# A change to a kernel

A Trainium2 kernel in Tile. Each change is traced through the code before it is run; then its result is given, and at the end why.

## The inputs

From the reference program:

~~~python
kernel_name = 'mk_seq_preln_d4_jaxref_r8_3be235'
~~~

The reference program's inputs, by name, type and shape:

~~~text
L0_attn_x: float32 [2, 1024, 128]
L0_attn_ln_g: float32 [128]
L0_attn_ln_b: float32 [128]
L0_attn_W_in: float32 [128, 512]
L0_attn_conv_w: float32 [256, 4]
L0_attn_conv_b: float32 [256]
L0_attn_W_xp: float32 [256, 40]
L0_attn_W_dt: float32 [8, 256]
L0_attn_b_dt: float32 [256]
L0_attn_A_log: float32 [256, 16]
L0_attn_D_param: float32 [256]
L0_attn_W_out: float32 [256, 128]
L0_attn_res_scale: float32 [1]
L0_ffn_wg: float32 [32, 128]
L0_ffn_w1: float32 [32, 128, 128]
L0_ffn_w2: float32 [32, 128, 128]
L0_ffn_w3: float32 [32, 128, 128]
L0_ffn_sw1: float32 [128, 128]
L0_ffn_sw2: float32 [128, 128]
L0_ffn_sw3: float32 [128, 128]
L1_attn_wq: float32 [128, 128]
L1_attn_w_down: float32 [128, 64]
L1_attn_wk_up: float32 [64, 128]
L1_attn_wv_up: float32 [64, 128]
L1_attn_wo: float32 [128, 128]
L1_ffn_router_w: float32 [128, 8]
L1_ffn_router_b: float32 [8]
L1_ffn_w1: float32 [8, 128, 512]
L1_ffn_b1: float32 [8, 512]
L1_ffn_w2: float32 [8, 512, 128]
L1_ffn_b2: float32 [8, 128]
L1_ffn_ow1: float32 [128, 512]
L1_ffn_ob1: float32 [512]
L1_ffn_ow2: float32 [512, 128]
L1_ffn_ob2: float32 [128]
L2_attn_Wq: float32 [128, 128]
L2_attn_Wk: float32 [128, 128]
L2_attn_Wv: float32 [128, 128]
L2_attn_Wo: float32 [128, 128]
L2_ffn_weight: float32 [128, 128]
L2_ffn_alpha: float32 [1]
L2_ffn_bias: float32 [128]
L3_attn_qkv_w: float32 [128, 384]
L3_attn_qkv_b: float32 [384]
L3_attn_qn_scale: float32 [8]
L3_attn_qn_bias: float32 [8]
L3_attn_kn_scale: float32 [8]
L3_attn_kn_bias: float32 [8]
L3_attn_ttt_gate: float32 [128, 512]
L3_attn_ttt_val: float32 [128, 512]
L3_attn_ttt_proj: float32 [512, 128]
L3_attn_proj_w: float32 [128, 128]
L3_attn_proj_b: float32 [128]
L3_ffn_router_w: float32 [7, 128]
L3_ffn_w_gate: float32 [7, 128, 512]
L3_ffn_w_up: float32 [7, 128, 512]
L3_ffn_w_down: float32 [7, 512, 128]
L3_ffn_sw_gate: float32 [1, 128, 512]
L3_ffn_sw_up: float32 [1, 128, 512]
L3_ffn_sw_down: float32 [1, 512, 128]
~~~

## The kernel

This version passes the check below. Parts that the changes do not touch are left out, as marked.

~~~python
from contextlib import ExitStack
import numpy as np
import concourse.bass as bass
import concourse.tile as tile
from concourse import mybir
from concourse.ap import dram_disjoint_views
F32 = mybir.dt.float32
BF16 = mybir.dt.bfloat16
I32 = mybir.dt.int32
AF = mybir.ActivationFunctionType
ALU = mybir.AluOpType
AX = mybir.AxisListType
# ... lines 13 to 18 left out
B = 2
L = 1024
TPB = L // P
CH = 512
# ... lines 23 to 42 left out
def _constants():
# ... lines 44 to 57 left out
    ang = np.outer(np.arange(L, dtype=np.float32), inv).astype(np.float32)
# ... lines 59 to 70 left out
class Room:
    def __init__(self, ap):
        self.ap, self.at, self.made = ap, 0, {}
    def tile(self, shape, dtype, tag=None, name=None, **kw):
        n = int(np.prod(shape[1:]))
        if tag not in self.made:
            assert self.at + n <= self.ap.shape[1], (tag, self.at, n)
            self.made[tag] = self.at, n
            self.at += n
        at, m = self.made[tag]
        assert m == n, tag
        v = self.ap[0 : shape[0], at : at + n]
        if dtype != F32:
            v = v.bitcast(dtype)
        if len(shape) == 2:
            return v
        names = "abc"[: len(shape) - 1]
        return v.rearrange(f"p ({' '.join(names)}) -> p {' '.join(names)}", **dict(zip(names, shape[1:])))
class Route:
    E, CAP, K, HB = 32, 320, 4, NT // 2
    W = D + 2 * K + 1
    def __init__(self, net, pool, keep, h):
# ... lines 93 to 107 left out
        s = slice(h * self.HB, (h + 1) * self.HB)
        self.nc.vector.tensor_copy(self.xf[:, :, self.W - 1 : self.W], net.tok[:, s].unsqueeze(2))
    def tile(self, tag, *shape):
        return self.pool.tile([P, self.HB, *shape], F32, tag=tag, name=tag)
# ... lines 112 to 123 left out
    def apply(self, x):
# ... lines 125 to 129 left out
        for i in range(self.HB):
            src, out = self.half(x)[:, i, :], self.xf[:, i, 0:D]
            if i % 2:
                nc.vector.tensor_scalar(out, src, mv[:, i, 0:1], r[:, i : i + 1], ALU.subtract, ALU.mult)
            else:
                nc.scalar.activation(out, src, AF.Identity, bias=m[:, i : i + 1], scale=r[:, i : i + 1])
# ... lines 136 to 227 left out
class Net:
# ... lines 229 to 231 left out
    def pool(self, ctx, name, bufs=1, **kw):
        return ctx.enter_context(self.tc.tile_pool(name=name, bufs=bufs, **kw))
    def psum(self, ctx, name, bufs=1):
        return self.pool(ctx, name, bufs, space=PSUM)
# ... lines 236 to 246 left out
    def row(self, pool, src, width, tag):
        t = pool.tile([P, width], F32, tag=tag, name=tag)
        self.nc.sync.dma_start(t, src.partition_broadcast(P))
# ... lines 250 to 259 left out
    def ln_stats(self, x, tiles, g):
        nc = self.nc
        st, mv, rstd = tiles
        s = slice(4 * g, 4 * g + 4)
# ... lines 264 to 269 left out
    def ln_apply(self, x, out, tiles, g):
        nc = self.nc
        st, mv, rstd = tiles
        s = slice(4 * g, 4 * g + 4)
# ... lines 274 to 288 left out
        tiles = self.ln_tiles(pool, tag)
        for g in range(NT // 4):
            self.ln_group(x, out, tiles, g)
    def transpose_tokens(self, src, dst, ps, tag="tp"):
        for g in range(NT // 4):
            t = ps.tile([P, CH], F32, tag=tag, name=tag)
            for j in range(4):
                self.tr(t[:, j * P : (j + 1) * P], src[:, 4 * g + j, :])
            self.evac(dst[:, g * CH : (g + 1) * CH], t)
    def softmax(self, src, out, G, pool):
        nc = self.nc
        mx = pool.tile([P, NT], F32, tag="smx", name="smx")
        nc.vector.tensor_reduce(mx, src, AX.X, ALU.max)
        nc.vector.tensor_tensor(out, src, mx.unsqueeze(2).to_broadcast([P, NT, G]), ALU.subtract)
# ... lines 303 to 355 left out
    def setup(self):
# ... lines 357 to 363 left out
        at = 0
        for n, w in _CONST_COLS[:-2]:
            setattr(self, n, tab[:, at : at + w])
            at += w
# ... lines 368 to 375 left out
        self.dram = self.pool(self.ctx, "dram", space=DRAM)
        self.none = self.dram.tile([3, 4 * L], BF16, name="none", tag="none")
# ... lines 378 to 380 left out
    def rows(self):
        self.xe0 = self.dram.tile([32 * 320, 137], F32, name="xe0", tag="xe0")
        self.oe0 = self.dram.tile([4 * N + 1, D], F32, name="oe0", tag="oe0")
        self.xe1 = self.dram.tile([8 * 160, D], F32, name="xe1", tag="xe1")
        self.oe1 = self.dram.tile([8 * 160 + 1, D], F32, name="oe1", tag="oe1")
        self.xe3 = self.dram.tile([38 * P, 133], F32, name="xe3", tag="xe3")
        self.oe3 = self.dram.tile([2 * N + 1, D], F32, name="oe3", tag="oe3")
# ... lines 388 to 428 left out
    def mamba(self, weights, route=None, ins=None):
# ... lines 430 to 432 left out
        G = L // CH
# ... lines 434 to 449 left out
        lw = keep.tile([P, 2, L], F32, tag="lw", name="lw")
        cd = self.dram.tile([NS, N], F32, name="cd", tag="cd")
        with first as ctx2:
# ... lines 453 to 456 left out
            xnT = pa.tile([P, B, L + 3], F32, tag="xnT", name="xnT")
            up = pa.tile([P, B, L + 3], F32, tag="up", name="up")
# ... lines 459 to 462 left out
            both = [(b, hf) for b in range(B) for hf in range(2)]
            def cols(b, g):
                return slice(b * L + g * CH, b * L + (g + 1) * CH)
# ... lines 466 to 468 left out
            cv = pa.tile([P, B, L], F32, tag="cv", name="cv")
            def moments(g):
                s = slice(4 * g, 4 * g + 4)
# ... lines 472 to 499 left out
            with tc.manual_schedule(engines={mybir.EngineType.PE, mybir.EngineType.Activation}):
# ... lines 501 to 509 left out
                for b in range(B):
# ... lines 511 to 517 left out
                for b in range(B):
# ... lines 519 to 524 left out
                    nc.vector.tensor_scalar(
                        v, up[:, b, 0:L], conv[:, 0:1], vecs[:, 0, 1:2], ALU.mult, ALU.add
                    )
                    for k in range(1, 4):
                        nc.vector.scalar_tensor_tensor(
                            v, up[:, b, k : k + L], conv[:, k : k + 1], v, ALU.mult, ALU.add
# ... lines 531 to 540 left out
                def steps(b, hf):
                    t = ps2.tile([P, L], F32, tag="dt", name="dt")
# ... lines 543 to 549 left out
                    e = es[b, hf] = pa.tile([P, L], F32, tag=f"e{b}{hf}", name="e")
                    nc.scalar.activation(e, t, AF.Abs, bias=bias)
                    nc.vector.tensor_scalar(dt[:, hf, b * L : (b + 1) * L], t, bias, 0.0, ALU.add, ALU.max)
                for b in range(B):
# ... lines 554 to 560 left out
                    nc.scalar.activation(u2[:, 1, b * L : (b + 1) * L], cv[:, b, :], AF.Silu)
# ... lines 562 to 572 left out
                for b in range(B):
# ... lines 574 to 578 left out
                    tok = slice(b * L, (b + 1) * L)
                    nc.sync.dma_start(cd[:, tok], cb[0:NS, tok])
                    t = ps.tile([P, TPB, NS], F32, tag="a", name="bt")
                    for i in range(TPB):
                        o = b * L + i * P
# ... lines 584 to 593 left out
                for b, hf in both:
                    tok = slice(b * L, (b + 1) * L)
# ... lines 596 to 608 left out
        with ExitStack() as ctx2:
# ... lines 610 to 612 left out
            units = [(b, n + m, hf) for b in range(B) for n in range(0, NS, 2) for hf in range(2) for m in range(2)]
            made, carried, tags = {}, {}, {}
            ys = {}
            states = [(b, n) for b in range(B) for n in range(NS)]
            def scale(k, half):
                b, n = states[k]
                if half == 0:
                    c = sc.tile([P, L], F32, tag="c", name="c")
                    nc.sync.dma_start(c, cd[n, b * L : (b + 1) * L].partition_broadcast(P))
# ... lines 622 to 629 left out
            def make(u):
                b, n, hf = units[u]
                dBT, c = tags[b, n]
                dA = sc.tile([P, L], F32, tag="dA", name="dA")
                nc.scalar.activation(dA, dt[:, hf, b * L : (b + 1) * L], AF.Exp, scale=am[:, hf, n : n + 1])
                t = ps_b.tile([P, L], F32, tag="b", name="dBu")
# ... lines 636 to 641 left out
            def carry(u):
                dA, t, c = made.pop(u)
                h = sc.tile([P, L], F32, tag="h", name="h")
                nc.vector.tensor_tensor_scan(h, dA, t, 0.0, ALU.mult, ALU.add)
                hc = sc.tile([P, L], F32, tag="hc", name="hc", bufs=2)
                nc.gpsimd.tensor_tensor(hc, h, c, ALU.mult)
                carried[u] = hc
            def add(u):
                b, n, hf = units[u]
                if n == 0:
                    ys[hf] = ps_y.tile([P, L], F32, tag=f"y{hf}", name=f"y{hf}")
                hc = carried.pop(u)
                for g in range(G):
                    s = slice(g * CH, (g + 1) * CH)
                    self.mm(ys[hf][:, s], self.ident, hc[:, s], start=n == 0, stop=n == NS - 1)
            def close(b, hf):
                tok = slice(b * L, (b + 1) * L)
                yt = sc.tile([P, L], F32, tag="h", name="yt")
# ... lines 660 to 663 left out
            def project(b, g):
                o = ps_b.tile([P, 4, D], F32, tag="b", name="o")
                for i in range(4):
                    for hf in range(2):
                        at = b * L + (4 * g + i) * P
                        self.mm(
                            o[:, i, :], zs[:, hf, at : at + P], w_out[:, hf, :],
                            start=hf == 0, stop=hf == 1,
                        )
                s = slice(b * TPB + 4 * g, b * TPB + 4 * g + 4)
# ... lines 674 to 679 left out
            def ring():
                return ps_b.tile([P, L], F32, tag="b", name="ring")
# ... lines 682 to 703 left out
            with tc.manual_schedule(engines={eng.PE, eng.Activation, eng.Pool}):
# ... lines 705 to 708 left out
                for u in range(len(units)):
# ... lines 710 to 716 left out
                    for f in after.get(u, ()):
# ... lines 718 to 730 left out
    def moe0(self, first, ins, begin_next=None):
# ... lines 732 to 737 left out
        with ExitStack() as ctx:
# ... lines 739 to 755 left out
            def shared(g):
                xfT = (first, second)[g // 2].xfT
                s = slice(g % 2 * CH, (g % 2 + 1) * CH)
# ... lines 759 to 768 left out
                s = slice(4 * g, 4 * g + 4)
                nc.vector.tensor_tensor(x[:, s, :], x[:, s, :], o, ALU.add)
            pairs = {}
            def take(q):
# ... lines 773 to 775 left out
                ta = ps.tile([P, CH], F32, tag="o", name="ta")
                tb = ps.tile([P, CH], F32, tag="o2", name="tb")[:, 0:P]
                for j in range(4):
                    self.tr(ta[:, j * P : (j + 1) * P], xe[:, j, 0:D])
                self.tr(tb, xe[:, 4, 0:D])
                nc.scalar.copy(xeT[:, 0:512], ta)
# ... lines 782 to 786 left out
                dst = wk.tile([P, 5], I32, tag="dst", name="dst", bufs=5)
# ... lines 788 to 796 left out
                nc.vector.tensor_scalar(dst, row, float(4 * N), None, ALU.min)
                pairs[q] = [xeT, w, dst]
            def into(q):
                xeT = pairs[q][0]
                hT = wk.tile([P, 640], F32, tag="hT", name="hT")
                for m in range(2):
                    e = 2 * q + m
                    s = slice(m * CAP, (m + 1) * CAP)
# ... lines 805 to 811 left out
            def out_of(q):
                hT, w, dst = pairs.pop(q)
# ... lines 814 to 827 left out
                for j in range(5):
                    nc.gpsimd.indirect_dma_start(
                        out=outs[5 * q + j],
                        out_offset=bass.IndirectOffsetOnAxis(ap=dst[:, j : j + 1], axis=0),
# ... lines 832 to 870 left out
            for g in range(NCHUNK):
                s = slice(4 * g, 4 * g + 4)
# ... lines 873 to 877 left out
    def attn1_begin(self, ctx, after=None):
        nc, a = self.nc, self.a
        po = self.pool(ctx, "a_one", side="right")
        wo = po.tile([P, D], F32, tag="wo", name="wo")
        nc.sync.dma_start(wo, a["L1_attn_wo"])
        sets = []
        fixed = po.tile([7, 2, P], BF16, tag="fixed", name="fixed")
        if after is not None:
            nc.gpsimd.tensor_copy(fixed[0:1, :, 0:1], after.unsqueeze(1).to_broadcast([1, 2, 1]))
        nc.vector.tensor_copy(fixed[:, 0, :], self.rowq[0:7, :])
        nc.vector.tensor_copy(fixed[:, 1, :], self.rowk[0:7, :])
        for n in range(3):
            s = []
            for k, m in enumerate("qk"):
                t = po.tile([P, 4, L], BF16, tag=f"{m}s{n}", name=f"{m}s")
                nc.sync.dma_start(
                    t[72:79].rearrange("p j (i t) -> p (j i) t", t=P),
                    fixed[:, k : k + 1, :].to_broadcast([7, 4 * TPB, P]),
                )
                s.append(t)
            sets.append(s)
        stacks = self.stacks("a")
        nc.sync.dma_start(self.none.rearrange("r (p n) -> (r p) n", p=16), self.nought)
        wq = po.tile([P, 2, D], F32, tag="wq", name="wq")
        nc.sync.dma_start(wq[:, 0, :], a["L1_attn_wq"])
        wd = po.tile([P, 64], F32, tag="wd", name="wd")
        nc.sync.dma_start(wd, a["L1_attn_w_down"])
        wk = po.tile([64, 2, D], F32, tag="wk", name="wk")
        nc.sync.dma_start(wk[:, 0, :], a["L1_attn_wk_up"])
        wv = po.tile([64, D], F32, tag="wv", name="wv")
        nc.sync.dma_start(wv, a["L1_attn_wv_up"])
        cs = po.tile([P, 2, L], F32, tag="cs", name="cs")
        nc.scalar.dma_start(cs.rearrange("p k l -> p (k l)"), a["consts"][:, TAB : TAB + 2 * L])
        for w in (wq, wk):
            v = w.rearrange("p s (c t) -> p s c t", t=2)
            nc.gpsimd.tensor_copy(v[:, 1, :, 0], v[:, 0, :, 1])
            nc.gpsimd.tensor_copy(v[:, 1, :, 1], v[:, 0, :, 0])
        return wo, sets, stacks, wq, wd, wk, wv, cs
    def attn1(self, ctx, begun, load_next=None):
        nc, tc, x = self.nc, self.tc, self.x
        H, HD = 16, 8
        scale = float(1.0 / np.sqrt(np.float32(HD)))
        wo, sets, stacks, wq, wd, wk, wv, cs = begun
        pv = self.pool(ctx, "a_v", side="right")
# ... lines 922 to 929 stand in the diff
        with ExitStack() as ctx2:
            pl = self.pool(ctx2, "a_l", side="right")
            pt = self.pool(ctx2, "a_t", bufs=2, side="right")
            ps = self.psum(ctx2, "a_ps", bufs=6)
            h = pl.tile([P, NT, D], F32, tag="h", name="h")
            hT = pl.tile([P, N], F32, tag="hT", name="hT")
            latT = pl.tile([64, N], F32, tag="latT", name="latT")
            self.layernorm(x, h, pl, "l")
            self.transpose_tokens(h, hT, ps, "a")
            for g in range(NCHUNK):
                s = slice(g * CH, (g + 1) * CH)
                t = ps.tile([P, CH], F32, tag="a", name="lat")
                self.mm(t[:64, :], wd, hT[:, s])
                self.evac(latT[:, s], t[:64, :])
            for g in range(NCHUNK):
                s = slice(g * CH, (g + 1) * CH)
                l = slice(g % 2 * CH, (g % 2 + 1) * CH)
                for m, (w, src) in enumerate(((wq, hT), (wk, latT))):
                    rot = []
                    for k in range(2):
                        t = ps.tile([P, CH], F32, tag="a", name="qk")
                        self.mm(t, w[:, k, :], src[:, s])
                        r = pt.tile([P, CH], F32, tag=f"r{k}", name="r")
                        nc.vector.tensor_tensor(r, t, cs[:, k, l], ALU.mult)
# ... lines 954 to 961 stand in the diff
                    self.mm(t, latT[:, n * P : (n + 1) * P], wv)
                    nc.scalar.copy(
                        vs[n // TPB][:, n % TPB, :, 0:HD], t.rearrange("p (h c) -> p h c", h=H)
                    )
        pw = self.pool(ctx, "a_w", bufs=2, side="right")
        ps_m = self.psum(ctx, "a_m", bufs=2)
        ps_s = self.psum(ctx, "a_s", bufs=3)
        ps_o = self.psum(ctx, "a_o")
        o = ps_o.tile([P, CH], F32, tag="o", name="o")
        nc.vector.memset(o, 0.0)
        later = []
        placed = set()
        def maxima(u, half):
            qs, ks = sets[u % 3]
            nm = pn.tile([P, 4, 4], F32, tag="nm", name="nm")
            if half:
                nm2 = pn.tile([P, 4, 4, 2], F32, tag="nm2", name="nm2")
            for i in range(4 * half, 4 * half + 4):
                lo, nk = i * P, (i + 1) * P
                for c in range(0, nk, CH):
                    e = min(c + CH, nk)
                    m = min(e, lo)
                    for pr in range(2):
                        s = ps_m.tile([P, 2, CH], F32, tag="m", name="s")
                        for jj in range(2):
                            j = 2 * pr + jj
                            for r, f, l in ((75, c, m), (79, max(c, lo), e)):
                                if l > f:
                                    self.mm(s[:, jj, f - c : l - c], qs[:r, j, lo:nk], ks[:r, j, f:l])
                        js = slice(2 * pr, 2 * pr + 2)
                        if half:
                            nc.vector.tensor_reduce(nm2[:, js, i % 4, c // CH], s[:, :, : e - c], AX.X, ALU.max)
                        else:
                            nc.vector.tensor_reduce(
                                nm[:, js, i % 4], s[:, :, : e - c], AX.X, ALU.max, negate=True
                            )
                        yield 0.2 + 2 * (e - c) / 960
            if half:
                nc.vector.tensor_reduce(nm, nm2, AX.X, ALU.max, negate=True)
            nb = pn.tile([P, 3, 4, 4], BF16, tag="nb", name="nb")
            nr = pn.tile([P, 4, 4], F32, tag="nr", name="nr")
            nc.gpsimd.tensor_copy(nb[:, 0], nm)
# ... lines 1004 to 1006 left out
            def place():
# ... lines 1008 to 1016 left out
                placed.add((u, half))
            later.append([5, place])
        outs = {}
        def attend(u, qc):
            b, g = u // 4, u % 4
            qs, ks = sets[u % 3]
            if (b, qc) not in outs:
                outs[b, qc] = pw.tile([P, 4, CH], F32, tag=f"oS{qc}", name="oS")
            last = 4 * qc + 3
            def values(kb, at, p):
                for j in range(4):
                    self.mm(
                        o[32 * j : 32 * j + HD + 1, at:], vs[b][:, kb, 4 * g + j, :],
                        p[:, j, : CH - at], start=kb == 0, stop=kb == last,
                    )
            waiting = None
            for kb in range(last + 1):
                at = max(0, kb * P - qc * CH)
                w = CH - at
                q0 = qc * CH + at
                d = P if kb >= 4 * qc else 0
                kk = slice(kb * P, (kb + 1) * P)
                p = pw.tile([P, 4, CH], F32, tag="p", name="p", bufs=3)
                for pr in (1, 0):
                    ss = [ps_s.tile([P, CH], F32, tag="s", name="sT") for _ in range(2)]
                    for jj in range(2):
                        j = 2 * pr + jj
                        for r, f, l in ((79, 0, d), (75, d, w)):
                            if l > f:
                                self.mm(ss[jj][:, f:l], ks[:r, j, kk], qs[:r, j, q0 + f : q0 + l])
                    for jj in range(2):
                        nc.scalar.activation(p[:, 2 * pr + jj, :w], ss[jj][:, :w], AF.Exp, scale=scale)
                    yield 0.3 + 2 * w / 1200
                if waiting is not None:
                    values(*waiting)
                waiting = (kb, at, p)
            def end(waiting=waiting, oS=outs[b, qc]):
                values(*waiting)
                nc.scalar.copy(oS[:, g, :], o)
                if pieces:
                    pieces.pop(0)(oS[0:1, g, 0:1])
                if g == 3:
                    self.outputs(oS, wo, b * TPB + 4 * qc, pw, ps_s, later)
            later.append([1, end])
        pieces = []
        if load_next is not None:
            self.loaded, piece = load_next()
            pieces = [lambda after, e=e: piece(e, after) for e in range(8)]
        with tc.manual_schedule(engines={mybir.EngineType.PE}):
            units = [(u, half if u < 7 else 1 - half) for u in range(8) for half in range(2)]
# ... lines 1067 to 1074 stand in the diff
        hi, mid, lo = parts = [pool.tile([P, CH], BF16, tag=f"part{c}", name="part", bufs=4) for c in range(3)]
        r = pool.tile([P, CH], F32, tag="rest", name="rest")
        nc.scalar.copy(hi, v)
# ... lines 1078 to 1098 stand in the diff
            while later and later[0][0] <= 0:
                later.pop(0)[1]()
        while A:
# ... lines 1102 to 1109 stand in the diff
                if c is None:
                    ready[m] = tm + 7.0
                    M.pop(0)
                else:
                    tm += c
            elif can_a:
                if (u, part) not in ga:
                    ga[u, part] = attend(u, part)
                    ta = max(ta, ready[u, part])
                c = next(ga[u, part], None)
                if c is None:
# ... lines 1121 to 1126 stand in the diff
        while later:
            tick()
    def outputs(self, o, wo, n, pw, ps, later):
        steps = [self.project1(o[:, :, i * P : (i + 1) * P], wo, n + i, pw, ps) for i in range(4)]
        for k in range(6):
            for i in range(4):
                if 0 <= k - i < 3:
                    later.append([len(later) + 1, steps[i][k - i]])
    def project1(self, o, wo, n, pw, ps):
        nc, x = self.nc, self.x
        st = {}
        def first():
            t = ps.tile([P, 4, P], F32, tag="s", name="ot")
            for g in range(4):
                self.tr(t[:, g, :], o[:, g, :])
            th = t.rearrange("p g (j c) -> p (g j) c", j=4)
            rs = pw.tile([P, 16], F32, tag="rs", name="rs")
            nc.vector.reciprocal(rs, th[:, :, 8])
            st["os"] = pw.tile([P, 16, 8], F32, tag="os", name="os", bufs=3)
            nc.vector.tensor_tensor(
                st["os"], th[:, :, 0:8], rs.unsqueeze(2).to_broadcast([P, 16, 8]), ALU.mult
            )
        def second():
            t = ps.tile([P, 4, P], F32, tag="s", name="oT")
            self.tr(t[:, 0, :], st["os"].rearrange("p h d -> p (h d)"))
            st["oT"] = pw.tile([P, P], F32, tag="oT", name="oT", bufs=3)
            nc.scalar.copy(st["oT"], t[:, 0, :])
        def third():
            t = ps.tile([P, 4, P], F32, tag="s", name="pr")
            self.mm(t[:, 0, :], st["oT"], wo)
            nc.vector.tensor_tensor(x[:, n, :], x[:, n, :], t[:, 0, :], ALU.add)
        return first, second, third
    def load_moe1(self):
        nc, a = self.nc, self.a
        t = self.big()
        w1 = t[:, 0:4096].rearrange("p (e h) -> p e h", e=8)
        w2 = t[:, 4096:8192].rearrange("p (e c d) -> p e c d", e=8, c=4)
        def piece(e, after=None):
            for k, (w, src) in enumerate((
                (w1[:, e], a["L1_ffn_w1"][e]),
                (w2[:, e], a["L1_ffn_w2"][e].rearrange("(c p) d -> p c d", p=P)),
            )):
                if after is not None:
                    at = 4096 * k + CH * e
                    nc.gpsimd.tensor_copy(t[0:1, at : at + 1], after)
                nc.sync.dma_start(w, src)
# ... lines 1173 to 1270 left out
                for c in range(4):
                    self.mm(oa, hT[:, c, 0:128], w2[:, e, c, :], start=c == 0, stop=c == 3)
                for c in range(4):
                    self.mm(ob, hT[:, c, 128:160], w2[:, e, c, :], start=c == 0, stop=c == 3)
                oe = wk.tile([P, 2, D], F32, tag="oe", name="oe")
                be = b2[:, e * D : (e + 1) * D]
                nc.vector.tensor_tensor(oe[:, 0, :], oa, be, ALU.add)
                nc.vector.tensor_tensor(oe[:32, 1, :], ob, be[:32], ALU.add)
                nc.sync.dma_start(self.oe1[e * CAP : e * CAP + 128, :], oe[:, 0, :])
                nc.sync.dma_start(self.oe1[e * CAP + 128 : (e + 1) * CAP, :], oe[:32, 1, :])
            for i in range(NT):
                gt = wk.tile([P, D], F32, tag="gt", name="gt", bufs=4)
                nc.gpsimd.indirect_dma_start(
                    out=gt,
                    out_offset=None,
                    in_=self.oe1,
                    in_offset=bass.IndirectOffsetOnAxis(ap=idx[:, i : i + 1], axis=0),
                )
                nc.vector.tensor_tensor(x[:, i, :], x[:, i, :], gt, ALU.add)
    def attn2(self):
        nc, a, x, tc = self.nc, self.a, self.x, self.tc
        H, HD, KW = 16, 8, 192
        scale = float(1.0 / HD**0.5)
        with ExitStack() as ctx:
            po = self.pool(ctx, "b_one")
            wT = po.tile([P, 4, D], F32, tag="wT", name="wT")
            maskq = po.tile([P, 3, KW], BF16, tag="maskq", name="maskq")
            nc.vector.tensor_copy(maskq, self.bandq.unsqueeze(1).to_broadcast([P, 3, KW]))
            nc.vector.memset(maskq[:, 0, 0:64], NEG)
            maskk = po.tile([P, 2, KW], BF16, tag="maskk", name="maskk")
            nc.vector.tensor_copy(maskk, self.bandk.unsqueeze(1).to_broadcast([P, 2, KW]))
            vs = [po.tile([P, TPB, H, HD + 1], F32, tag=f"v{b}", name="v") for b in range(B)]
            for t in vs:
                nc.gpsimd.memset(t[:, :, :, HD : HD + 1], 1.0)
            sets = []
            fixed = po.tile([3, P], BF16, tag="fixed", name="fixed")
            nc.vector.tensor_copy(fixed, self.rowk[0:3, :])
            for n in range(3):
                s = [po.tile([P, 4, L], BF16, tag=f"{m}s{n}", name=f"{m}s") for m in "qk"]
                nc.sync.dma_start(
                    s[1][72:75].rearrange("p j (i t) -> p (j i) t", t=P),
                    fixed.unsqueeze(1).to_broadcast([3, 4 * TPB, P]),
# ... lines 1313 to 1320 stand in the diff
                pt = self.pool(ctx2, "b_t", bufs=2)
                ps = self.psum(ctx2, "b_ps", bufs=6)
                raw = pl.tile([P, 4, D], F32, tag="raw", name="raw")
                for k, name in enumerate(("Wq", "Wk", "Wv", "Wo")):
                    nc.sync.dma_start(raw[:, k, :], a["L2_attn_" + name])
                t = ps.tile([P, 4, D], F32, tag="a", name="wtp")
                for k in range(4):
                    self.tr(t[:, k, :], raw[:, k, :])
                nc.vector.tensor_copy(wT, t)
                h = pl.tile([P, NT, D], F32, tag="h", name="h")
                hT = pl.tile([P, N], F32, tag="hT", name="hT")
                self.layernorm(x, h, pl, "l")
                self.transpose_tokens(h, hT, ps, "a")
                for g in range(NCHUNK):
                    s = slice(g * CH, (g + 1) * CH)
                    for k in range(2):
                        t = ps.tile([P, CH], F32, tag="a", name="qk")
                        self.mm(t, wT[:, k, :], hT[:, s])
# ... lines 1339 to 1346 stand in the diff
                        self.mm(t, hT[:, n * P : (n + 1) * P], wT[:, 2, :])
                        nc.scalar.copy(
                            vs[n // TPB][:, n % TPB, :, 0:HD], t.rearrange("p (h c) -> p h c", h=H)
                        )
            pw = self.pool(ctx, "b_w", bufs=2)
            ps_m = self.psum(ctx, "b_m", bufs=2)
            ps_s = self.psum(ctx, "b_s", bufs=3)
            ps_o = self.psum(ctx, "b_o")
            o = ps_o.tile([P, CH], F32, tag="o", name="o")
            nc.vector.memset(o, 0.0)
            later = []
            placed = set()
            def maxima(u, half):
                qs, ks = sets[u % 3]
                nm = pn.tile([P, 4, 4], F32, tag="nm", name="nm")
                for i in (4 * half, 4 * half + 2):
                    for pr in range(2):
                        s = ps_m.tile([P, 2, CH], F32, tag="m", name="s")
                        for jj in range(2):
                            m = maskq[:, 0:2] if i == 0 else maskq[:, 1:3]
                            self.mm(
                                s[:, jj, 0 : 2 * KW], self.eye, m.rearrange("p c w -> p (c w)"), stop=False
                            )
                        for ii in range(2):
                            lo = 0 if i + ii else 64
                            q0 = (i + ii) * P
                            for jj in range(2):
                                j = 2 * pr + jj
                                self.mm(
                                    s[:, jj, ii * KW + lo : (ii + 1) * KW], qs[:72, j, q0 : q0 + P],
                                    ks[:72, j, q0 - 64 + lo : q0 + P], start=False, stop=ii == 1,
                                )
                        nc.vector.tensor_reduce(
                            nm[:, 2 * pr : 2 * pr + 2, i % 4 : i % 4 + 2],
                            s[:, :, 0 : 2 * KW].rearrange("p j (i w) -> p j i w", i=2), AX.X, ALU.max, negate=True,
                        )
                        yield 1.0
                nb = pn.tile([P, 3, 4, 4], BF16, tag="nb", name="nb")
                nr = pn.tile([P, 4, 4], F32, tag="nr", name="nr")
                nc.gpsimd.tensor_copy(nb[:, 0], nm)
                nc.gpsimd.tensor_tensor(nr, nm, nb[:, 0], ALU.subtract)
                nc.gpsimd.tensor_copy(nb[:, 1], nr)
                nc.gpsimd.tensor_tensor(nb[:, 2], nr, nb[:, 1], ALU.subtract)
                def place():
# ... lines 1391 to 1399 left out
                    placed.add((u, half))
                later.append([5, place])
            outs = {}
            def attend(u, _):
                b, g = u // 4, u % 4
                qs, ks = sets[u % 3]
                waiting, before = None, None
                def values(kb, p, before):
                    qc = kb // 4
                    if (b, qc) not in outs:
                        outs[b, qc] = pw.tile([P, 4, CH], F32, tag=f"oS{qc}", name="oS")
                    for k in range(2):
                        c = (kb + k) % 4 * P
                        for j in range(4):
                            self.mm(
                                o[32 * j : 32 * j + HD + 1, c : c + P], vs[b][:, kb + k, 4 * g + j, :],
                                p[:, j, k * KW : k * KW + P], stop=kb + k == 0,
                            )
                        if kb + k:
                            q = p if k else before
                            at = (k ^ 1) * KW + P
                            for j in range(4):
                                self.mm(
                                    o[32 * j : 32 * j + HD + 1, c : c + 64], vs[b][:, kb + k - 1, 4 * g + j, :],
                                    q[:, j, at : at + 64], start=False,
                                )
                    if kb % 4 == 2:
                        oS = outs[b, qc]
                        nc.scalar.copy(oS[:, g, :], o)
                        if g == 3:
                            self.outputs(oS, wT[:, 3, :], b * TPB + 4 * qc, pw, ps_s, later)
                for kb in range(0, TPB, 2):
                    p = pw.tile([P, 4, 2 * KW], F32, tag="p", name="p", bufs=4)
                    w = 2 * KW if kb < TPB - 2 else KW + P
                    for pr in (1, 0):
                        ss = [ps_s.tile([P, CH], F32, tag="s", name="sT") for _ in range(2)]
                        for jj in range(2):
                            self.mm(ss[jj][:, :w], self.eye, maskk.rearrange("p c w -> p (c w)")[:, :w], stop=False)
                        for k in range(2):
                            k0 = (kb + k) * P
                            wk = min(KW, L - k0)
                            for jj in range(2):
                                j = 2 * pr + jj
                                self.mm(
                                    ss[jj][:, k * KW : k * KW + wk], ks[:75, j, k0 : k0 + P],
                                    qs[:75, j, k0 : k0 + wk], start=False, stop=k == 1,
                                )
                        for jj in range(2):
                            nc.scalar.activation(p[:, 2 * pr + jj, :w], ss[jj][:, :w], AF.Exp, scale=scale)
                        yield 1.0
                    if waiting is not None:
# ... lines 1451 to 1461 stand in the diff
        with ExitStack() as ctx:
            po = self.pool(ctx, "t_one")
            ps = self.psum(ctx, "t_ps", bufs=2)
            ps1 = self.psum(ctx, "t_ps1")
            w = po.tile([P, D], F32, tag="w", name="w")
            nc.sync.dma_start(w, a["L2_ffn_weight"])
            alpha = self.row(po, a["L2_ffn_alpha"], 1, "alpha")
            bias = self.row(po, a["L2_ffn_bias"], D, "bias")
            dl = po.tile([P, 2], F32, tag="dl", name="dl")
            nc.vector.tensor_reduce(dl[:, 0:1], w, AX.X, ALU.add, apply_absolute_value=True)
            t = ps1.tile([P, P], F32, tag="s", name="s")
            self.mm(t[:, 0:1], self.ones, dl[:, 0:1])
            nc.vector.tensor_scalar(dl[:, 0:1], t[:, 0:1], 1.0 / (D * D), 0.7, ALU.mult, ALU.mult)
            nc.vector.tensor_scalar_mul(dl[:, 1:2], dl[:, 0:1], -1.0)
            lt = po.tile([P, D], F32, tag="lt", name="lt")
            wt = po.tile([P, D], F32, tag="wt", name="wt")
            nc.vector.tensor_scalar(lt, w, dl[:, 1:2], None, ALU.is_lt)
            nc.vector.scalar_tensor_tensor(wt, w, dl[:, 0:1], lt, ALU.is_gt, ALU.subtract)
            nc.vector.tensor_scalar_mul(wt, wt, alpha)
            wT = po.tile([P, D], F32, tag="wT", name="wT")
            t = ps1.tile([P, P], F32, tag="s", name="wtp")
            self.tr(t, wt)
            nc.vector.tensor_copy(wT, t)
            h = po.tile([P, NT, D], F32, tag="h", name="h")
            hT = po.tile([P, N], F32, tag="hT", name="hT")
            self.layernorm(x, h, po, "l")
            self.transpose_tokens(h, hT, ps)
            for g in range(4):
                s = slice(4 * g, 4 * g + 4)
                nc.gpsimd.tensor_tensor(
                    x[:, s, :], x[:, s, :], bias.unsqueeze(1).to_broadcast([P, 4, D]), ALU.add
                )
                t = ps.tile([P, 4, D], F32, tag="o", name="o")
                for j in range(4):
                    n = 4 * g + j
                    self.mm(t[:, j, :], hT[:, n * P : (n + 1) * P], wT)
                nc.vector.tensor_tensor(x[:, s, :], x[:, s, :], t, ALU.add)
    def newton_schulz(self, accs, grad_scale, pool, ps_a, ps, ps_s):
        nc = self.nc
        ca, cb, cc = 3.4445, -4.775, 2.0315
        W = 512
        R3 = range(3)
        if self.nsc is None:
# ... lines 1505 to 1515 left out
        def steps(am, rm, k):
            pm = [None] * 3
            for i in range(k):
                q, last = [], i == k - 1
                for n in R3:
                    t = ps_a.tile([P, P], F32, tag=f"acc{n}", name="AR")
                    self.mm(t, am[n], rm[n])
                    q.append(small("Q", n))
                    nc.vector.tensor_tensor(q[n], t, da, ALU.add)
                if not last:
                    u = []
                    for n in R3:
                        t = ps.tile([P, P], F32, tag="big", name="U")
                        self.mm(t, am[n], q[n])
                        u.append(small("U", n))
                        nc.scalar.copy(u[n], t)
                    for n in R3:
                        t = ps_a.tile([P, P], F32, tag=f"acc{n}", name="A")
                        self.mm(t, q[n], u[n])
                        am[n], rm[n] = small("A", n), small("R", n)
# ... lines 1536 to 1550 left out
        for n, acc in enumerate(accs):
# ... lines 1552 to 1556 left out
            xs.append(g)
        xts = []
        for n, g in enumerate(xs):
# ... lines 1560 to 1564 left out
            xts.append(xt)
# ... lines 1566 to 1576 left out
        for n in R3:
            t = gram(xts[n], n)
            am.append(small("A", n))
            rm.append(small("R", n))
# ... lines 1581 to 1594 left out
        for n in R3:
            t = gram(xts[n], n)
            am[n], rm[n] = small("A", n), small("R", n)
# ... lines 1598 to 1605 left out
        for n, g in enumerate(xs):
            t = ps.tile([P, W], F32, tag="big", name="x")
            self.mm(t, pm[n], g)
            out.append(t)
        return out
    def ttt(self):
# ... lines 1612 to 1614 left out
        with ExitStack() as ctx:
# ... lines 1616 to 1687 left out
            with ExitStack() as ctx2:
# ... lines 1689 to 1694 left out
                for _ in range(STEPS):
                    acc = [ps_a.tile([P, W], F32, tag=f"acc{n}", name=f"acc{n}") for n in range(3)]
                    for i in range(NT):
                        tk = slice(i * P, (i + 1) * P)
# ... lines 1699 to 1740 left out
                    for th, g in zip((gate, val, pjT), xs):
# ... lines 1742 to 1746 left out
            with ExitStack() as ctx2:
                wk = self.pool(ctx2, "l_o", bufs=2)
                ps = self.psum(ctx2, "l_ops", bufs=2)
                for g in range(NCHUNK):
                    s = slice(g * CH, (g + 1) * CH)
# ... lines 1752 to 1766 left out
                    ts_ = slice(4 * g, 4 * g + 4)
# ... lines 1768 to 1771 left out
    def load_moe3(self):
        nc, a = self.nc, self.a
        v = self.big().rearrange("p (e k h) -> p e k h", e=8, k=3)
        for e in range(8):
            pre, at = ("L3_ffn_w_", e) if e < 7 else ("L3_ffn_sw_", 0)
            nc.sync.dma_start(v[:, e, 0, :], a[pre + "gate"][at])
            nc.sync.dma_start(v[:, e, 1, :], a[pre + "up"][at])
            nc.sync.dma_start(
                v[:, e, 2, :].rearrange("p (c d) -> p c d", c=4),
                a[pre + "down"][at].rearrange("(c p) d -> p c d", p=P),
            )
        return v
    def moe3(self, wts):
        nc, a, x, tc = self.nc, self.a, self.x, self.tc
        E, TL = 7, 38
        with ExitStack() as ctx:
# ... lines 1788 to 1882 left out
            def hidden(g, c):
                if c == 0:
                    shared[g] = wk.tile([P, 4, CH], F32, tag="hT", name="hT")
                s = slice(g * CH, (g + 1) * CH)
                hc = slice(c * P, (c + 1) * P)
# ... lines 1888 to 1893 left out
            def down(g):
# ... lines 1895 to 1902 left out
                s = slice(4 * g, 4 * g + 4)
# ... lines 1904 to 1907 left out
            def take(q):
# ... lines 1909 to 1913 left out
                t = ps.tile([P, CH], F32, tag="tp", name="ta")
# ... lines 1915 to 1921 left out
                dst = wk.tile([P, 4], I32, tag="dst", name="dst", bufs=3)
# ... lines 1923 to 1935 left out
                nc.vector.tensor_scalar(dst[:, :m], row[:, :m], float(2 * N), None, ALU.min)
                groups[q // 4] = xeT, w, dst
            def into(t):
                at = nc.values_load(
                    off[0:1, t : t + 1], engines=[mybir.EngineType.PE], min_val=0, max_val=6 * 1536,
                    skip_runtime_bounds_check_because="it is at most 6 times 1536 by the minimum above",
# ... lines 1942 to 1946 left out
                self.mm(G, tok, flat[:, bass.ds(at, CH)])
                self.mm(U, tok, flat[:, bass.ds(at + CH, CH)])
                nc.scalar.activation(h, G, AF.Silu)
                nc.vector.tensor_tensor(h, h, U, ALU.mult)
                tiles[t] = [at, h]
# ... lines 1952 to 1959 left out
            def out_of(t):
                at, hT = tiles.pop(t)
                _, w, dst = groups[t // 4]
                o = ps.tile([P, 4, D], F32, tag="o", name="oe")[:, 0, :]
                for c in range(4):
                    self.mm(
                        o, hT[:, c * P : (c + 1) * P], flat[:, bass.ds(at + (2 * CH + c * P), P)],
# ... lines 1967 to 1970 left out
                nc.gpsimd.indirect_dma_start(
                    out=outs[t],
                    out_offset=bass.IndirectOffsetOnAxis(ap=dst[:, t % 4 : t % 4 + 1], axis=0),
# ... lines 1974 to 2015 left out
            for g in range(NCHUNK):
                s = slice(4 * g, 4 * g + 4)
# ... lines 2018 to 2068 left out
def kernel(**inputs):
# ... lines 2070 to 2082 left out
    out = nc.dram_tensor("out_0_dram", (B, L, D), F32, kind="ExternalOutput").ap()
# ... lines 2084 to 2087 left out
~~~

## The check

Each version is built for the chip and then run in the instruction-level simulator with its race detector on. The run must end, and the outputs must be finite and agree with the reference within bounds. A version can fail by a data race, a semaphore race, a deadlock, NaN or inf, wrong values, a read of memory that it has not written, or a refusal by the build. The simulator fills memory that was never written with NaN and refuses most reads of bytes that still belong to an earlier tile. Tile gives a tile its slot at its first write; tiles of one tag take their slots in the order in which the code first writes them, while other ready work may be reordered; a deadlock over slots is found when the kernel is built.

## Change 1, to the kernel above

~~~diff
--- before.py
+++ after.py
@@ -922,8 +922,8 @@
         vs = [pv.tile([P, TPB, H, HD + 1], F32, tag=f"v{b}", name="v") for b in range(B)]
         for t in vs:
             nc.gpsimd.memset(t[:, :, :, HD : HD + 1], 1.0)
-        def expand(u):
-            self.expand(u, sets, stacks)
+        def expand(u, only=None):
+            self.expand(u, sets, stacks, only)
             if u >= 3:
                 nc.sync.dma_start(sets[u % 3][0][72:75], self.none.rearrange("p (j l) -> p j l", j=4))
         pn = self.pool(ctx, "a_n", bufs=2, side="right")
@@ -954,8 +954,10 @@
                         rot.append(r)
                     nc.gpsimd.tensor_tensor(rot[0], rot[0], rot[1], ALU.add)
                     self.split3(rot[0], m, g, stacks, pt)
+                if g < 2:
+                    expand(0, g)
                 if g == 1:
-                    for u in range(3):
+                    for u in range(1, 3):
                         expand(u)
                 for n in range(4 * g, 4 * g + 4):
                     t = ps.tile([P, D], F32, tag="a", name="v")
@@ -1067,8 +1069,11 @@
             self.interleave(list(units), list(units), maxima, attend, placed, expand, later)
     def stacks(self, tag):
         return [
-            [self.dram.tile([16 * r, L], BF16, name=f"{tag}{m}{b}", tag=f"{tag}{m}{b}") for m, r in (("q", 24), ("k", 40))]
-            for b in range(B)
+            [
+                [self.dram.tile([16 * r, L // n], BF16, name=f"{tag}{m}{b}{i}", tag=f"{tag}{m}{b}{i}") for i in range(n)]
+                for m, r in (("q", 24), ("k", 40))
+            ]
+            for b, n in ((0, 2), (1, 1))
         ]
     def split3(self, v, keys, g, stacks, pool):
         nc = self.nc
@@ -1078,21 +1083,27 @@
         nc.gpsimd.tensor_tensor(r, v, hi, ALU.subtract)
         nc.scalar.copy(mid, r)
         nc.vector.tensor_tensor(lo, r, mid, ALU.subtract)
-        s = slice(g % 2 * CH, (g % 2 + 1) * CH)
-        t = stacks[g // 2][keys].rearrange("(h c d) n -> c h d n", h=16, d=8)
+        to = stacks[g // 2][keys]
+        s = slice(0, CH) if len(to) > 1 else slice(g % 2 * CH, (g % 2 + 1) * CH)
+        t = to[g % len(to)].rearrange("(h c d) n -> c h d n", h=16, d=8)
         eng = nc.gpsimd if g > 1 else nc.sync
         for c in range(5 if keys else 3):
             eng.dma_start(t[c, :, :, s], parts[c % 3])
-    def expand(self, u, sets, stacks):
-        for dst, src in zip(sets[u % 3], stacks[u // 4]):
-            v = src.rearrange("(h r) n -> r h n", h=16)[:, 4 * (u % 4) : 4 * (u % 4) + 4, :]
-            for s in range(3):
-                at = 0 if dst is sets[u % 3][0] else 8 * s
-                self.nc.sync.dma_start(dst[24 * s : 24 * s + 24], v[at : at + 24])
-    def interleave(self, M, A, maxima, attend, placed, expand, later):
+    def expand(self, u, sets, stacks, only=None):
+        halves = stacks[u // 4][0]
+        w = L // len(halves)
+        for i in range(len(halves)):
+            if only is not None and i != only:
+                continue
+            for dst, src in zip(sets[u % 3], stacks[u // 4]):
+                v = src[i].rearrange("(h r) n -> r h n", h=16)[:, 4 * (u % 4) : 4 * (u % 4) + 4, :]
+                for s in range(3):
+                    at = 0 if dst is sets[u % 3][0] else 8 * s
+                    self.nc.sync.dma_start(dst[24 * s : 24 * s + 24, :, i * w : (i + 1) * w], v[at : at + 24])
+    def interleave(self, M, A, maxima, attend, placed, expand, later, hold=0.0):
         gm, ga = {}, {}
         tm = ta = 0.0
-        ready = {}
+        ready, brought = {}, {}
         def tick():
             for e in later:
                 e[0] -= 1
@@ -1102,8 +1113,9 @@
             u, part = A[0]
             can_m = bool(M) and (M[0][0] < 3 or all(v > M[0][0] - 3 for v, _ in A))
             can_a = (u, part) in placed
-            if can_m and not (can_a and max(ta, ready[u, part]) <= tm):
-                m = M[0]
+            free = max(tm, brought.get(M[0][0], 0.0)) if can_m else 0.0
+            if can_m and not (can_a and max(ta, ready[u, part]) <= free):
+                m, tm = M[0], free
                 if m not in gm:
                     gm[m] = maxima(*m)
                 c = next(gm[m], None)
@@ -1121,6 +1133,7 @@
                     A.pop(0)
                     if all(v != u for v, _ in A) and u + 3 < 8:
                         expand(u + 3)
+                        brought[u + 3] = ta + hold
                 else:
                     ta += c
             tick()
@@ -1313,8 +1326,8 @@
                 )
                 sets.append(s)
             stacks = self.stacks("b")
-            def expand(u):
-                self.expand(u, sets, stacks)
+            def expand(u, only=None):
+                self.expand(u, sets, stacks, only)
             pn = self.pool(ctx, "b_n", bufs=2)
             with ExitStack() as ctx2:
                 pl = self.pool(ctx2, "b_l")
@@ -1339,8 +1352,10 @@
                         v = pt.tile([P, CH], F32, tag="v", name="v")
                         nc.vector.tensor_copy(v, t)
                         self.split3(v, k, g, stacks, pt)
+                    if g < 2:
+                        expand(0, g)
                     if g == 1:
-                        for u in range(3):
+                        for u in range(1, 3):
                             expand(u)
                     for n in range(4 * g, 4 * g + 4):
                         t = ps.tile([P, D], F32, tag="a", name="v")
@@ -1451,11 +1466,11 @@
                         values(*waiting)
                     waiting = (kb, p, before)
                     before = p
-                later.append([1, lambda: values(*waiting)])
+                later.insert(0, [1, lambda: values(*waiting)])
             with tc.manual_schedule(engines={mybir.EngineType.PE}):
                 self.interleave(
                     [(u, half) for u in range(8) for half in range(2)], [(u, 1) for u in range(8)],
-                    maxima, attend, placed, expand, later,
+                    maxima, attend, placed, expand, later, hold=6.0,
                 )
     def ternary(self):
         nc, a, x = self.nc, self.a, self.x
~~~

### Trace

1. The hunks in order.
 - `attn1.expand` takes `only` and passes it on.
 - The `attn1` loop calls `expand(0, g)` for g = 0 and 1, then units 1 and 2 at g = 1.
 - `stacks` makes batch 0's DRAM tiles as two of [16r, 512] and batch 1's as one of [16r, 1024], under new tags.
 - `split3` picks the tile and the column slice.
 - `expand` loops over halves.
 - `interleave` gains `hold`, `brought` and `free`.
 - `attn2` gets the same `expand` edits, `later.insert(0, ...)` and `hold=6.0`.

2. Stack shapes and names. For `b, n in ((0, 2), (1, 1))` the tags are aq00, aq01, ak00, ak01, aq10 and ak10, and the same six with "b". None repeats. `stacks[b][m]` is now a list, and both printed consumers, `split3` and `expand`, index it that way. `attn1_begin` only hands it on.

3. `split3` by trips. At g=0, `to` has two tiles, `s` is 0:512 and `to[0]` is written. At g=1, `to[1]` is written at 0:512. At g=2 and 3, `to` has one tile, `g % 1` is 0, and `s` is 0:512 then 512:1024. The target `t[c, :, :, s]` is [16, 8, 512] each time, which matches 128 by 512 source elements. With c up to 3 (q, r=24) or 5 (k, r=40), every row is written.

4. `expand` by trips. For `expand(0, 0)`, `halves` has length 2 and w=512, and only i=0 runs. The source is `src[0]` viewed (r, h, n), four heads, rows `at : at + 24`, giving [24, 4, 512]. The destination `dst[24*s : 24*s+24, :, 0:512]` has the same shape. The k rows reach 16+24 = 40, the tile's r. `expand(0, 1)` fills 512:1024. Units 1 to 3 have `only=None` and fill both halves. Units 4 to 7 have w=1024 and one trip.

5. Does `expand(0, 0)` read DRAM before it is written? It stands after the loop over q and k for g=0, so both `split3` calls for half 0 precede it, and half 1 is a different tile. Tile derives the read-after-write order from tile accesses, and a wait on the DMA's semaphore follows. The Trainium skill's DMA page says a DMA reading what an earlier one wrote needs exactly that completion wait and that a shared queue does not give it. Here the wait comes from the tracked dependency, not from the queue. `expand(0, 0)` depends only on g=0 work, so standing before the g=1 stores on the sync queue forms no cycle. Closed.

6. Rows 72 and up of the sets. `attn1` re-zeroes q rows 72:75 only for `u >= 3`; units 0 to 2 have them from `fixed`, which the early expand (rows 0:72) does not touch. In `attn2` the maxima read `qs[:72]`, and the attends wait on `placed`.

7. `interleave` legality. `free` reads `M[0][0]` only if `can_m`. `brought[u + 3]` uses the `u` taken from `A[0]` before the pop. `ready[u, part]` is set in the iteration in which the maxima generator ends, before its `place` can run. Each pass advances M, advances A or ticks, so the Python loop ends. M still cannot pass a unit whose set is in use, through `all(v > M[0][0] - 3 ...)`, which is unchanged.

8. Does the new clock disturb `attn1`, where `end` is still appended with delay 1 and could sit behind twelve output steps while the next attend overwrites `o`? Costs: the maxima of a unit come to about 24 (7 for half 0, 17 for half 1), the attends to about 22.5. M reaches unit u+3 near 24u+72; A waits on `ready` and ends unit u near 24u+47. So `brought[u+3]`, with hold 0, lies below `tm` when it is read, and `free` equals `tm`. The emitted order in `attn1` is essentially the old one. Closed on these estimates.

9. `attn2`: the last `values` of a unit. `attend` ends inside `next`, after `later.insert(0, [1, ...])`; the same pass reaches `tick()`, which takes it to 0 and pops it from the head at once. The next unit's first `values` comes after four more yields. So unit u's kb=6 matmuls and `nc.scalar.copy(oS[:, g, :], o)` are emitted before unit u+1 writes `o`. The lambda's `waiting` is the cell of its own generator, final by then. The insert happens outside `for e in later`, so the iteration is not disturbed.

10. Could the insert reorder the places? It puts one entry in front; the others keep their order, so `(u, 0)` is still placed before `(u, 1)`, and A's test on part 1 covers both halves.

11. Do pending places exhaust `nb` (bufs=2) and stall PE? With cost 1 per yield, A starts at tm=15. Unit 0 ends at 23 (`brought[3]`=29), unit 1 at 31 (`brought[4]`=37), unit 2 at 39 (`brought[5]`=45); unit 3 runs 44 to 52. Its `outputs` at kb=2 (ta=50) and at the end (ta=52) queue 24 steps, the last due about 20 ticks after the end. `place` for (5, 1), queued near tm=53, stands behind them.

12. Meanwhile A runs unit 4 until 60. Then A waits for (5, 1), and M goes on through unit 6, tm 58 to 66. The twenty ticks expire near tm=65. At most (5, 1), (6, 0) and perhaps (6, 1) are pending. A third `nb` would wait for (5, 1)'s place, but its `nm` still has a slot, because the two earlier `nm` tiles are read by copies whose `nb` has a slot. PE would be held only by a fifth half's `nm`, and the place is emitted before that. No cycle. The place body itself is left out, but unchanged.

13. Other `attn2` slots. `p` has four buffers: current, `waiting` and `before` of one unit, and the previous unit's last pair is released by the immediate `values`. `oS` has two slots per tag for two batches. Output batches stay first in, first out, so `os` and `oT` (bufs=3) see at most three in flight. `ps_s` tiles are drained by each step.

14. Set reuse in `attn2`. `expand(u + 3)` is emitted just before the last `values` of u, but `values` does not read `qs` or `ks`; all reads of `qs` and `ks` precede it. No wait points forward.

15. Weighing: no shape, name, order or slot fault was found. The riskiest new access is the half read `v[at : at + 24]` of `src[i]`, closed by `to[g % len(to)]`, which writes the same tile before the `if g < 2` call. The front insert is closed by the `tick()` in the same pass. The remaining doubt is the slot estimate in step 12. The forecast is a pass.

Verdict before the run: it passes the check (chance of passing: 88 in 100).

### Result

The version passed the check. It also gave the right result on a Trainium2 chip.

## Why change 1 passed

A near version deadlocked:

~~~text
DeadlockException: Deadlock detected!
Tile p_9984 (needed by I-9993, InstActivation from kernel.py::1463) is waiting for a slot of tag 'p' (without tag= or offset=, a tile's tag is its name) of pool 'b_w' (bufs=4); all of that tag's slots are held by p_9727, p_9788, p_9883, p_9938.
Tile sT_10000 (needed by I-10002, InstMatmult from kernel.py::243) is waiting for a slot of tag 's' of pool 'b_s' (bufs=3); all of that tag's slots are held by sT_9985, sT_9986, sT_9999.
If the tiles on a line above must be live at the same time, raise bufs= for their tag or give some of them another tag.
  line 2099, in kernel: with tile.TileContext(nc) as tc:
~~~

From that version to this one:

~~~diff
--- before.py
+++ after.py
@@ -1467,5 +1467,5 @@
                     waiting = (kb, p, before)
                     before = p
-                later.append([1, lambda: values(*waiting)])
+                later.insert(0, [1, lambda: values(*waiting)])
             with tc.manual_schedule(engines={mybir.EngineType.PE}):
                 self.interleave(
~~~

The place most easily broken is the closing `values(*waiting)` of an `attn2` unit. It reads the unit's last two `p` tiles, as `p` and as `before`. PE stands in `tc.manual_schedule`, so its matmuls keep the written order.

In the near version, `later.append([1, lambda: values(*waiting)])` puts that closing behind queued places and output steps, because `tick` pops only from the head. The next unit then scores first. Its kb=0 and kb=2 tiles and the old pair fill `bufs=4`; its kb=4 tile is likely p_9984. The activation I-9993 waits for that slot. sT_9985 and sT_9986 are likely the pair awaiting those activations; with sT_9999 they hold all three slots of tag 's', so matmul I-10002 waits for sT_10000. The freeing `values` stands later in PE's order: a cycle. The rule is the message's: a tile waits until a slot of its tag is free.

`later.insert(0, [1, ...])` puts the closing at the head, and the same pass's `tick()` runs it before the next unit scores. A unit then needs only current, `waiting` and `before`.

The original kernel had the append and passed. Likely its order, without `hold=6.0` and `brought`, ran more maxima steps, hence ticks, before the next unit's kb=4 scores; no run isolates this.

The trace in hindsight. The forecast was right. Steps 9 and 13 decided it: the front insert runs in the same pass, and "the previous unit's last pair is released by the immediate `values`". The near version's message names that very tag, 'p' of 'b_w'. Recounted: `attn1` maxima 6.9 + 17.1 = 24.0, attends 6.7 + 15.9 = 22.6; `attn2` 8 yields per unit on either side; 24 output steps. Steps 8, 11 and 12 rest on those schedule estimates, and step 12 also on the left-out body of `place`; the pass settles the `nb` doubt for this schedule. Step 15 put the half-stack read first, while the run places the danger at the front insert.

To carry over. When a change alters how two generators are interleaved under a manual PE schedule, check that every deferred PE consumer which frees a pool slot is written before the PE work that depends on that slot, counting the queue entries ahead of it.
